# A change to a kernel

A Trainium2 kernel in raw Bass. Each change is traced through the code before it is run; then its result is given, and at the end why.

## The inputs

The reference program's inputs, by name, type and shape:

~~~text
L0_attn_a_x: float32 [4, 256, 256]
L0_attn_a_W_in: float32 [9248, 256]
L0_attn_a_conv_w: float32 [512, 1, 4]
L0_attn_a_conv_b: float32 [512]
L0_attn_a_A_log: float32 [32]
L0_attn_a_D_param: float32 [512]
L0_attn_a_dt_bias: float32 [32]
L0_attn_a_W_out: float32 [256, 512]
L0_attn_b_Wq: float32 [2048, 256]
L0_attn_b_Wk: float32 [2048, 256]
L0_attn_b_Wv: float32 [4096, 256]
L0_attn_b_Wo: float32 [256, 4096]
L0_attn_b_Wq_conv: float32 [2048, 128, 4]
L0_attn_b_bq_conv: float32 [2048]
L0_attn_b_Wk_conv: float32 [2048, 128, 4]
L0_attn_b_bk_conv: float32 [2048]
L0_attn_b_Wg: float32 [16, 256]
L0_attn_b_bg: float32 [16]
L0_attn_b_Wb: float32 [16, 256]
L0_attn_b_bb: float32 [16]
L0_ffn_gate_w: float32 [16, 256]
L0_ffn_sgate_w: float32 [1, 256]
L0_ffn_w13: float32 [16, 352, 256]
L0_ffn_w2: float32 [16, 256, 176]
L0_ffn_shared_gate_up_w: float32 [1408, 256]
L0_ffn_shared_down_w: float32 [256, 704]
~~~

## The kernel

This version passes the check below. Parts that the changes do not touch are left out, as marked.

~~~python
import math
from contextlib import ExitStack
import numpy as np
import concourse.bass as bass
from concourse import mybir
F32 = mybir.dt.float32
I32 = mybir.dt.int32
U32 = mybir.dt.uint32
FR = mybir.dt.float32r
BF16 = mybir.dt.bfloat16
ALU = mybir.AluOpType
ACT = mybir.ActivationFunctionType
AX_X = mybir.AxisListType.X
P = 128
BATCH, SEQ, DM = 4, 256, 256
TOKENS = BATCH * SEQ
KT = DM // P
CHUNK = 512
CHUNKS = TOKENS // CHUNK
SB_BASE = 16512
BLOCKS = TOKENS // P
EPS = 1e-5
MASKED = -1e30
BOUND = 80.0
A_HEADS, A_STATE, A_HD, A_TAPS = 32, 128, 16, 4
A_INNER = A_HEADS * A_HD
A_TILES = A_INNER // P
A_GROUP = P // A_HD
STEPS = A_HEADS * CHUNKS
ALL_UNITS = 2 * STEPS
PHASES = A_TILES * CHUNKS
PHASE_UNITS = ALL_UNITS // PHASES
QUAD = 4
QUAD_UNITS = 2 * QUAD
VALUE_UNIT, SUM_UNITS, GATE_UNIT, YS_UNIT, OUT_UNITS = 1, (2, 3), 4, 6, (9, 12)
T_UNIT, AWO_UNIT = 4, 14
M_RING = 16
PADDED = SEQ + A_TAPS - 1
B_HEADS, B_KD, B_V, B_TAPS = 16, 128, 256, 4
B_VT = B_V // P
PAIRS = SEQ // 2
PLANE = PAIRS + 4
EXPERTS, TOP_K, E_HIDDEN, S_HIDDEN = 16, 4, 176, 704
S_TILES = -(-S_HIDDEN // P)
HP = P // 2
LOGITS = 32
GATE_ROW = EXPERTS
MORE_TILES = 31
TILES = EXPERTS + MORE_TILES
LAST = 3
POOLED = TILES - LAST
TILE_PAIRS = TOKENS * TOP_K // P
HALF_E = E_HIDDEN // 2
E_STRIDE = KT * 2 * E_HIDDEN
ROW, ROW_ID, ROW_PR, ROW_NORM = 288, DM, DM + 1, DM + 1 + EXPERTS
DUMMY_ROWS = P
XG, YS, CHAINS, W_GROUPS = 8, 4, 2, 4
GROUP_E = EXPERTS // W_GROUPS
INIT_TILES = 8
RC_J, RC_SLOT, RC_MORE, RC_TILE, RC_W, RC_KEEP, RC_KEEP_EB, RC_AFTER, RC_ONES, RC_IDS = 0, 8, 24, 40, 72, 96, 224, 352, 480, 608
N_RC = RC_IDS
QKW, VOW, CONVW = KT * 2 * P, 2 * B_VT * DM, 2 * B_TAPS * P
TRI = 3 * P
N_CONST = 2 * P
N_APAR = A_TILES * (A_TAPS + 2) + 2
N_BPAR = 2
CHUNK_BLOCKS = CHUNK // P
HALF = SEQ // P
def build_layer(nc, xT, consts, a_vg, a_dt, a_heads, a_wo, a_par, ffn_w, router_w, route_c, moe_up, moe_down, b_qk, b_vo, b_conv,
                b_bg, b_par, out):
    ctx = ExitStack()
    with ctx:
        sems = {}
        def sem(name):
            if name not in sems:
                sems[name] = ctx.enter_context(nc.semaphore(name))
            return sems[name]
        def at_byte(name, offset, shape, dt=F32):
            return nc.alloc_sbuf_tensor_at(name, shape, dt, offset=SB_BASE + offset)
        def pair_at(name, offset, shape):
            n = 4 * math.prod(shape[1:])
            return at_byte(name + "_hi", offset, shape, FR), at_byte(name + "_lo", offset + n, shape, FR)
        x = at_byte("x", 0, [P, BLOCKS, DM])
        xn = pair_at("xn", 8192, [P, KT, TOKENS])
        const = at_byte("const", 24576, [P, N_CONST])
        ident = const[:, 0:P]
        causal = const[:, P:2 * P]
        zero_x = at_byte("zero_x", 25600, [P, CHUNK], BF16)
        zero_w = at_byte("zero_w", 26624, [P, P], BF16)
        warm = at_byte("warm", 26880, [P, 4])
        ps = ctx.enter_context(nc.psum_tensor("ps", [P, 8, CHUNK], F32))
# ... lines 92 to 97 stand in the diff
                  for f in range(2)]
        Z = 27008
        rows = at_byte("rows", Z, [P, BLOCKS, ROW])
        ln_n = rows[:, :, 0:DM]
        ln_st = at_byte("ln_st", Z + 185024, [P, BLOCKS, 6])
        ln_mv = at_byte("ln_mv", Z + 185216, [P, BLOCKS, 2])
        ln_v = at_byte("ln_v", Z + 185280, [P, BLOCKS])
        ln_s = at_byte("ln_s", Z + 185312, [P, BLOCKS])
        ln_r = at_byte("ln_r", Z + 185344, [P, BLOCKS])
        ln_t = at_byte("ln_t", Z + 185376, [P, BLOCKS])
        bmat = [pair_at(f"bmat{p}", Z + 4096 * p, [P, 2, P]) for p in range(3)]
        late = [at_byte(f"late{p}", Z + 4096 * p + 2048, [P, 2, 2, P]) for p in range(3)]
        cmat = [pair_at(f"cmat{p}", Z + 12288 + 4096 * p, [P, CHUNK]) for p in range(3)]
        e_a = at_byte("e_a", Z + 24576, [P, 2, TRI])
        m_a = at_byte("m_a", Z + 148832, [P, M_RING, TRI])
        a_vg_raw = at_byte("a_vg_raw", Z + 12288, [P, A_TILES, KT, 2, P])
        a_vg_w = pair_at("a_vg_w", Z + 20480, [P, A_TILES, KT, 2, P])
        a_dt_raw = at_byte("a_dt_raw", Z + 36864, [P, KT, P])
        a_dt_w = pair_at("a_dt_w", Z + 37888, [P, KT, P])
        ys = pair_at("ys", Z + 44032, [P, CHUNK])
        valT = at_byte("valT", Z + 48128, [P, A_TILES, TOKENS])
        gateT = at_byte("gateT", Z + 64512, [P, A_TILES, TOKENS])
        rows_a = at_byte("rows_a", Z + 80896, [P, 3, 2, SEQ])
        aw = pair_at("aw", Z + 87040, [P, A_GROUP, KT, 2, P])
        vpad = at_byte("vpad", Z + 119808, [P, A_TILES, BATCH, PADDED])
        aw_raw = at_byte("aw_raw", Z + 136384, [P, 2, KT, 2, P])
        awo_raw = at_byte("awo_raw", Z + 140480, [P, DM])
        awo = pair_at("awo", Z + 141504, [P, DM])
        yT = at_byte("yT", Z + 143552, [P, CHUNK])
        ncum_a = at_byte("ncum_a", Z + 145600, [P, BLOCKS, 32])
        apar = at_byte("apar", Z + 146624, [P, N_APAR])
        neg_a = at_byte("neg_a", Z + 146752, [P, 1])
        dec_z = at_byte("dec_z", Z + 146784, [P, SEQ])
        dec_e = at_byte("dec_e", Z + 147808, [P, SEQ])
        valz = at_byte("valz", Z + 173408, [P, 2, 2, CHUNK_BLOCKS, QUAD, 2 * A_HD])
        slot_init = at_byte("slot_init", Z + 181888, [P, ROW])
        a_conv_w = apar[:, 0:A_TILES * A_TAPS].rearrange("p (t j) -> p t j", j=A_TAPS)
        a_conv_b = apar[:, A_TILES * A_TAPS:A_TILES * (A_TAPS + 1)]
        a_d = apar[:, A_TILES * (A_TAPS + 1):A_TILES * (A_TAPS + 2)]
        a_log = apar[:, N_APAR - 2:N_APAR - 1]
        a_dt_b = apar[:, N_APAR - 1:N_APAR]
        planes = (at_byte("planes_hi", Z, [P, 2, BATCH, 3, PLANE], FR),
                  at_byte("planes_lo", Z + 38272, [P, 2, BATCH, 3, PLANE], FR))
        e_b = at_byte("e_b", Z + 12672, [P, 2, TRI])
        m_b = at_byte("m_b", Z + 15744, [P, 2, TRI])
        ms_b = pair_at("ms_b", Z + 18816, [P, 2, TRI])
        bg_z = at_byte("bg_z", Z + 12672, [P, 2, SEQ])
        bg_e = at_byte("bg_e", Z + 14720, [P, 2, SEQ])
        bg_cum = at_byte("bg_cum", Z + 16768, [P, SEQ])
        bg_ones = at_byte("bg_ones", Z + 17792, [P, SEQ])
        rows_b = at_byte("rows_b", Z + 24960, [P, CHUNKS, 2, SEQ])
        wsum = [pair_at(f"wsum{p}", Z + 29056 + 4096 * p, [P, 2, B_TAPS // 2, P]) for p in range(2)]
        ncum_b = at_byte("ncum_b", Z + 37248, [P, BLOCKS, 32])
        wbg_raw = at_byte("wbg_raw", Z + 87040, [P, KT, 2, P])
        wbg = pair_at("wbg", Z + 89088, [P, KT, 2, P])
        wqk_raw = at_byte("wqk_raw", Z + 93184, [P, KT, 2, P])
        wqk = pair_at("wqk", Z + 95232, [P, KT, 2, P])
        wvo_raw = at_byte("wvo_raw", Z + 99328, [P, 2, B_VT, DM])
        wvo = pair_at("wvo", Z + 103424, [P, 2, B_VT, DM])
        wconv_raw_all = at_byte("wconv_raw", Z + 111616, [P, CONVW + 2])
        wconv_raw = wconv_raw_all[:, 0:CONVW].rearrange("p (s j m) -> p s j m", s=2, j=B_TAPS)
        wsum_raw = at_byte("wsum_raw", Z + 115744, [P, 2, B_TAPS // 2, P])
        conv_bias = at_byte("conv_bias", Z + 117792, [P, 2, 2])
        bpar = at_byte("bpar", Z + 117824, [P, N_BPAR])
        fold = pair_at("fold", Z + 71424, [P, KT, DM])
        qsum = at_byte("qsum", Z + 75520, [P, CHUNKS, 2, PAIRS])
        q32 = at_byte("q32", Z + 50944, [P, CHUNKS, 2, 2, PAIRS])
        conv_y = at_byte("conv_y", Z + 55040, [P, CHUNKS, 2, PAIRS, 2])
        qf = [(at_byte(f"qf{p}", Z + (59136, 87040)[p], [P, CHUNKS, CHUNK]),
               at_byte(f"kf{p}", Z + 165248 + 16384 * p, [P, CHUNKS, CHUNK])) for p in range(2)]
        wconv = [pair_at(f"wconv{p}", Z + (63232, 120192)[p], [P, 2, B_TAPS, P]) for p in range(2)]
        vtok = [(at_byte("vtok0_hi", Z + 77568, [P, BLOCKS, DM], FR), at_byte("vtok0_lo", Z + 128384, [P, BLOCKS, DM], FR)),
                pair_at("vtok1", Z + 136576, [P, BLOCKS, DM])]
# ... lines 171 to 194 left out
        after = rc[:, RC_AFTER:RC_AFTER + P]
# ... lines 196 to 212 left out
        w13 = at_byte("w13", Z + 38272, [P, EXPERTS * E_STRIDE])
# ... lines 214 to 216 left out
        to_token = [at_byte(f"to_token{i}", Z + at, [P, BLOCKS, P], FR) for i, at in enumerate((9216, 13312, 4608)[:LAST])]
# ... lines 218 to 224 left out
        w2 = at_byte("w2", Z + 128000, [P, EXPERTS * E_STRIDE])
# ... lines 226 to 229 left out
        def mm3(o, w, v, first, last=True):
            nc.tensor.matmul(o, w[0], v[0], start=first, stop=False, skip_group_check=True)
            nc.tensor.matmul(o, w[0], v[1], start=False, stop=False, skip_group_check=True)
            return nc.tensor.matmul(o, w[1], v[0], start=False, stop=last, skip_group_check=True)
        def mm_hi(o, w, v, first):
            nc.tensor.matmul(o, w[0], v[0], start=first, stop=False, skip_group_check=True)
# ... lines 236 to 255 left out
        MADE = dict(warm=1, zero=2, vpad=3, early=4, qpad=8)
# ... lines 257 to 259 left out
        def x_final(eng, n, c):
            if n == 0:
                eng.wait_ge(sem(f"x_loaded{c}"), 16)
            elif n == 1:
                eng.wait_ge(sem("x_updated1"), 2 * (PHASES - CHUNKS + c) + 2)
            elif n == 3:
                eng.wait_ge(sem("x_updated3"), BATCH * (B_HEADS - 1) + 2 * c + 2)
            else:
                eng.wait_ge(sem("x_summed"), 2 * c + 2)
# ... lines 269 to 287 left out
        def keep_busy(pe, n, bank):
            for _ in range(n):
# ... lines 290 to 299 left out
        def warm_act(act, function, col=1):
            nc.scalar.activation(warm[:, col:col + 1], warm[:, 0:1], function)
# ... lines 302 to 335 left out
        def normed(eng, n, c=CHUNKS - 1):
            eng.wait_ge(sem("ln_done"), BATCH * n + 2 * c + 2)
# ... lines 338 to 342 left out
        def a_pe(pe):
            pe.wait_ge(sem("a_pro_w"), 1)
            products = A_PRODUCTS
            for n, (t, s, c) in enumerate(products):
                if n == products.index((-1, 0, 1)):
# ... lines 348 to 388 left out
        def fill_of(k):
# ... lines 390 to 393 left out
            return (g + c) * A_GROUP + FILL_AT.index(late) if late in FILL_AT and g + c < A_TILES else None
# ... lines 395 to 461 left out
        def a_phase_pe(pe, p):
            for n in range(PHASE_UNITS):
# ... lines 464 to 470 left out
                if n in OUT_UNITS and p > 0:
                    a_out_pe(pe, p - 1, OUT_UNITS.index(n), 3)
# ... lines 473 to 486 left out
        def a_act(act):
            act.wait_ge(sem("a_params"), 16)
            act.wait_ge(sem("dve_made"), MADE["vpad"])
            for n, (t, s, c) in enumerate(A_PRODUCTS):
# ... lines 491 to 611 left out
        def a_conv_dve(dve, step, t):
            dve.wait_ge(sem("a_pro_read"), 1 + max(A_PRODUCTS.index((t, 0, c)) for c in range(CHUNKS)))
# ... lines 614 to 641 left out
        def exponents_dve(e, row, ncum, b, h):
            for d in range(2):
                ins = nc.vector.scalar_tensor_tensor(e[:, d * P:(d + 1) * P], row[:, d * P:(d + 1) * P], ncum[:, 2 * b + d, bass.ds(h, 1)],
                                                     causal_ps, ALU.add, ALU.min)
            return ins
        def decays_act(e, row, ncum, b, h):
            nc.scalar.activation(e[:, 2 * P:TRI], row[:, P:SEQ], ACT.Exp, bias=ncum[:, 2 * b, bass.ds(h, 1)])
# ... lines 649 to 676 left out
        def a_phase_dve(dve, p):
            for n in range(PHASE_UNITS):
# ... lines 679 to 689 left out
                if p > 0 and n in SUM_UNITS:
                    a_sum_dve(dve, p - 1, SUM_UNITS.index(n))
                if p > 0 and n in OUT_UNITS:
                    a_out_dve(dve, p - 1, OUT_UNITS.index(n), 3)
# ... lines 694 to 768 left out
        def routed(eng, by, f, what):
            eng.wait_ge(sem(f"f_route_{by}"), dict(dve=6, act=2, pe=5)[by] * f + ROUTE[what])
        def gu_split(eng, f, i):
            if isinstance(i, int) and i < POOL_GU:
                eng.wait_ge(sem("f_gu_split"), POOL_GU * f + i + 1)
            else:
                eng.wait_ge(sem("f_gu_split_dve"), (S_TILES - POOL_GU) * f + i - POOL_GU + 1)
        def d_split(eng, f, i):
            if isinstance(i, int) and i < POOL_D:
                eng.wait_ge(sem("f_d_split"), POOL_D * f + i + 1)
            else:
                eng.wait_ge(sem("f_d_split_dve"), (S_TILES - POOL_D) * f + i - POOL_D + 1)
# ... lines 781 to 822 left out
                f_down_pe(pe, f, i - 1)
            f_down_pe(pe, f, S_TILES - 1)
            f_experts_pe(pe, f)
        def f_up_part_pe(pe, p, c, s):
            for k in range(KT):
                ins = mm3(ps[:, 2 * s + c, :], at(fgu, slice(None), p, k, s), at(xn, slice(None), k, cols(c)), k == 0, k == KT - 1)
            return ins
        def f_up_pe(pe, f, i, chunks=range(CHUNKS)):
            first = isinstance(i, int) and i == 0
            gu_split(pe, f, i)
            for c in chunks:
                if not first:
                    pe.wait_ge(sem("f_h"), HIDDENS * f + 2 * i + c - 1)
                for s in range(1 if i == S_TILES - 1 else 2):
                    ins = f_up_part_pe(pe, i % 2, c, s)
                ins.then_inc(sem("f_up_done"), 1)
        def f_down_pe(pe, f, i, chunks=range(CHUNKS)):
            p = i % 2
            d_split(pe, f, i)
            for c in chunks:
                pe.wait_ge(sem("f_h_split"), HIDDENS * f + 2 * i + c + 1)
                for t in range(CHUNK_BLOCKS):
                    ins = mm3(ps[:, 4 + 2 * c + t // 2, t % 2 * DM:(t % 2 + 1) * DM], at(fh, slice(None), p, block_of(c, t)),
                              at(fd, slice(None), p), i == 0 and t % 2 == 0, i == S_TILES - 1)
                ins.then_inc(sem("f_down_done"), 1)
        def f_experts_pe(pe, f):
            at_w = [None] * 3
            for t in range(-1, TILES + 2):
                if t + 1 < TILES:
                    e_turn_pe(pe, f, t + 1)
                if 0 <= t < TILES:
                    if t >= EXPERTS:
                        if t == EXPERTS:
                            routed(pe, "dve", f, "w_at")
                        at_w[t % 3] = pe.value_load(w_at_i[0:1, t - EXPERTS:t - EXPERTS + 1], min_val=0,
                                                    max_val=(EXPERTS - 1) * E_STRIDE)
                    e_up_pe(pe, f, t, at_w)
                if 0 <= t - 1 < TILES:
                    e_turn_h_pe(pe, f, t - 1)
                if 0 <= t - 2:
                    if t - 2 == TILES - 1:
                        e_last_pe(pe, f, 0)
                    e_down_pe(pe, f, t - 2, at_w)
            for i in range(1, LAST):
                e_last_pe(pe, f, i)
        def e_last_pe(pe, f, i):
            pe.wait_ge(sem("e_last_dve"), (CHUNKS + 1) * LAST * f + CHUNKS * LAST + i + 1)
            for b in range(BLOCKS):
                for part in range(2):
                    ins = nc.tensor.matmul(ps[:, b // 2, b % 2 * DM:(b % 2 + 1) * DM], to_token[i][:, b], y_last[part][:, i],
                                           start=i == 0 and part == 0 and b % 2 == 0, stop=i == LAST - 1 and part == 1,
                                           skip_group_check=True)
                if i == LAST - 1 and b % CHUNK_BLOCKS == CHUNK_BLOCKS - 1:
                    ins.then_inc(sem("f_route_pe"), 1)
        def e_turn_pe(pe, f, t):
            loaded(pe, f, t)
            if t < 2:
                pe.wait_ge(sem("f_h"), HIDDENS * (f + 1))
            else:
                pe.wait_ge(sem("e_xT"), TILES * f + t - 1)
            for k in range(KT):
                ins = nc.tensor.transpose(ps[:, t % 2, k * P:(k + 1) * P], xg[:, t % XG, k * P:(k + 1) * P], ident)
            ins.then_inc(sem("e_turned"), 1)
        def loaded(eng, f, t):
            eng.wait_ge(sem(f"xg_loaded{t % XG_SEMS}"), 16 * (XG_LOADS[t % XG_SEMS] * f + t // XG_SEMS + 1))
        XG_SEMS = 4
        XG_LOADS = [len(range(s, TILES, XG_SEMS)) for s in range(XG_SEMS)]
        def weights_of(w, t, at_w, first, width):
            if t < EXPERTS:
                return w[:, t * E_STRIDE + first:t * E_STRIDE + first + width]
            return w[:, first:][:, bass.ds(at_w[t % 3], width)]
        def e_up_pe(pe, f, t, at_w):
            pe.wait_ge(sem("e_xT"), TILES * f + t + 1)
# ... lines 896 to 902 stand in the diff
                                       start=k == 0, stop=k == KT - 1, skip_group_check=True)
            ins.then_inc(sem("e_up"), 1)
        def e_turn_h_pe(pe, f, t):
            pe.wait_ge(sem("e_h"), TILES * f + t + 1)
            if t < 2:
                pe.wait_ge(sem("f_shared"), BLOCKS * (f + 1))
            else:
                pe.wait_ge(sem("e_hT"), TILES * f + t - 1)
            for j in range(2):
                ins = nc.tensor.transpose(ps[0:HALF_E, 4 + t % 2, j * P:(j + 1) * P],
                                          e_h[:, t % 2, j * HALF_E:(j + 1) * HALF_E], ident)
            ins.then_inc(sem("e_turned_h"), 1)
        def e_down_pe(pe, f, t, at_w):
            pe.wait_ge(sem("e_hT"), TILES * f + t + 1)
            if t >= 2:
                pe.wait_ge(sem("e_y"), TILES * f + t - 1)
            if t - 2 >= POOLED:
                pe.wait_ge(sem("e_last_dve"), (CHUNKS + 1) * LAST * f + CHUNKS * LAST + t - 2 - POOLED + 1)
            for j in range(2):
                ins = nc.tensor.matmul(ps[:, 6 + t % 2, 0:DM], e_hT[0:HALF_E, t % 2, j],
                                       weights_of(w2[0:HALF_E], t, at_w, j * DM, DM),
                                       start=j == 0, stop=j == 1, skip_group_check=True)
            ins.then_inc(sem("e_down"), 1)
# ... lines 926 to 942 stand in the diff
            f_silu_act(act, f, 0, 1)
# ... lines 944 to 951 stand in the diff
                for c in range(CHUNKS):
                    f_hi_act(act, f, i, c)
                if i + 1 < S_TILES:
# ... lines 955 to 960 stand in the diff
                    e_xT_act(act, f, t + 1)
                if 0 <= t < TILES:
                    e_silu_act(act, f, t)
                if 0 <= t - 2:
                    e_y_act(act, f, t - 2)
                if f == 0 and t == POOLED - 3:
                    b_prepare_act(act)
        def e_xT_act(act, f, t):
            act.wait_ge(sem("e_turned"), TILES * f + t + 1)
            if t >= 2:
                act.wait_ge(sem("e_up"), TILES * f + t - 1)
            nc.scalar.copy(e_xT[:, t % 2], ps[:, t % 2, 0:KT * P].rearrange("p (k m) -> p k m", k=KT)).then_inc(sem("e_xT"), 1)
        def e_silu_act(act, f, t):
            act.wait_ge(sem("e_up"), TILES * f + t + 1)
            if t >= 2:
                act.wait_ge(sem("e_h"), TILES * f + t - 1)
            nc.scalar.activation(e_s[:, t % 2], ps[:, 2 + t % 2, 0:E_HIDDEN], ACT.Silu).then_inc(sem("e_silu"), 1)
        def e_y_act(act, f, t):
            act.wait_ge(sem("e_down"), TILES * f + t + 1)
            if t >= POOLED:
                nc.scalar.copy(y_last[0][:, t - POOLED], ps[:, 6 + t % 2, 0:DM]).then_inc(sem("e_y"), 1)
                return
            if t >= YS:
                added(act, f, t - YS)
            nc.scalar.copy(e_y[:, t % YS], ps[:, 6 + t % 2, 0:DM]).then_inc(sem("e_y"), 1)
        CHAIN = [len(range(q, POOLED, CHAINS)) for q in range(CHAINS)]
        ENDED = [t % CHAINS for t in range(POOLED - CHAINS, POOLED)]
        def added(eng, f, t):
            eng.wait_ge(sem(f"e_added{t % CHAINS}"), 16 * (CHAIN[t % CHAINS] * f + t // CHAINS + 1))
        def f_lgT_act(act, f, c):
            act.wait_ge(sem("f_logits"), CHUNKS * f + c + 1)
            nc.scalar.copy(lgT[0:LOGITS, cols(c)], ps[0:LOGITS, 4 + c, :]).then_inc(sem("f_lgT"), 1)
        def f_silu_act(act, f, i, c):
            act.wait_ge(sem("f_up_done"), HIDDENS * f + 2 * i + c + 1)
            nc.scalar.activation(f_s[f_rows(i), c], ps[0:HP if i == S_TILES - 1 else P, c, :], ACT.Silu).then_inc(sem("f_silu"), 1)
        def f_rows(i):
            return slice(HP, P) if i == S_TILES - 1 else slice(0, P)
        def f_hi_act(act, f, i, c):
            act.wait_ge(sem("f_h"), HIDDENS * f + 2 * i + c + 1)
            split_hi(at(fh, f_rows(i), i % 2, cols(c)), f_h[f_rows(i), c], "f_h_hi")
        def f_prepare_act(act, f):
            act.wait_ge(sem("f_rw_loaded"), 16 * f + 16)
            split_hi(at(rw, slice(None)), rw_raw[:], "f_rw_hi")
            f_up_weights_act(act, f, 0)
        def f_prepare_rest_act(act, f):
            f_up_weights_act(act, f, 1)
            split_hi(at(fd, slice(None), 0), raw_d(0), "f_d_hi")
        def f_up_weights_act(act, f, i):
            act.wait_ge(sem(f"f_w_loaded{i % 2}"), 16 * (S_TILES // 2 * f + i // 2 + 1))
            split_hi(at(fgu, slice(None), i % 2), raw_gu(i % 2), "f_gu_hi")
        def f_down_weights_act(act, f, i):
            if i >= 2:
                act.wait_ge(sem("f_down_done"), HIDDENS * f + 2 * (i - 1))
            split_hi(at(fd, slice(None), i % 2), raw_d(i % 2), "f_d_hi")
        def raw_gu(p):
            return fw_raw[:, p, 0:KT * 2 * P].rearrange("p (k s m) -> p k s m", k=KT, s=2)
        def raw_d(p):
            return fw_raw[:, p, KT * 2 * P:]
        def f_pool(pool, n, f):
            split_lo(pool, at(rw, slice(None)), rw_raw[:], "f_rw_hi", f + 1, "f_rw")
            if f == 1:
                pool.wait_ge(sem("ln_norm"), BLOCKS * n + CHUNK_BLOCKS)
            f_split_gu_pool(pool, f, 0)
            f_split_gu_pool(pool, f, 1)
            f_split_d_pool(pool, f, 0)
            normed(pool, n)
            nc.gpsimd.memset(rows[:, :, ROW_NORM + 1:], 0.0)
            nc.gpsimd.tensor_copy(rows[:].bitcast(I32)[:, :, ROW_ID], tokid[:]).then_inc(sem("pool_made"), 1)
            pool.wait_ge(sem("pool_made"), POOL_MADE["ids"] + f)
            pool.wait_ge(sem("slots_ready"), 16 * len(INITS))
            for i, k in enumerate(reversed(range(TOP_K))):
                for b in range(BLOCKS):
                    if i == 0 and b % CHUNK_BLOCKS == 0:
# ... lines 1034 to 1039 stand in the diff
                    added(pool, f, t - CHAINS)
                nc.gpsimd.indirect_dma_start(sums_d[f][t % CHAINS],
                                             bass.IndirectOffsetOnAxis(ap=xg[:, t % XG, ROW_ID:ROW_ID + 1].bitcast(U32), axis=0),
                                             e_y[:, t % YS], None, compute_op=ALU.add).then_inc(sem(f"e_added{t % CHAINS}"), 16)
        def f_split_gu_pool(pool, f, i):
            split_lo(pool, at(fgu, slice(None), i % 2), raw_gu(i % 2), "f_gu_hi", S_TILES * f + i + 1, "f_gu_split")
        def f_split_d_pool(pool, f, i):
            split_lo(pool, at(fd, slice(None), i % 2), raw_d(i % 2), "f_d_hi", S_TILES * f + i + 1, "f_d_split")
        def f_split_gu_dve(dve, f, i):
            dve.wait_ge(sem("f_gu_hi"), S_TILES * f + i + 1)
            nc.vector.tensor_tensor(fgu[1][:, i % 2], raw_gu(i % 2), f32(fgu[0][:, i % 2]), ALU.subtract
                                    ).then_inc(sem("f_gu_split_dve"), 1)
        def f_split_d_dve(dve, f, i):
            dve.wait_ge(sem("f_d_hi"), S_TILES * f + i + 1)
            nc.vector.tensor_tensor(fd[1][:, i % 2], raw_d(i % 2), f32(fd[0][:, i % 2]), ALU.subtract
                                    ).then_inc(sem("f_d_split_dve"), 1)
        def f_first_dve(dve, f):
            f_h_dve(dve, f, 0, 0)
            dve.wait_ge(sem("f_lgT"), CHUNKS * f + 1)
            dve.wait_ge(sem("f_logits"), CHUNKS * f + 2)
            nc.vector.tensor_copy(lgT[0:LOGITS, cols(1)], ps[0:LOGITS, 5, :]).then_inc(sem("f_lgT"), 1)
        def f_dve(dve, n, f):
            step = stepper(dve)
            f_lo_dve(dve, f, 0, 0)
            routed(dve, "pe", f, "lg_T")
            lg = ps[:, ROUTE_BANK, 0:BLOCKS * LOGITS].rearrange("p (i e) -> p i e", e=LOGITS)
            f_choose_dve(dve, f, lg, step)
            f_h_dve(dve, f, 0, 1)
            f_slots_dve(dve, f, step)
            f_lo_dve(dve, f, 0, 1)
            f_h_dve(dve, f, 1, 0)
            f_split_gu_dve(dve, f, 2)
            f_split_d_dve(dve, f, 1)
            f_lo_dve(dve, f, 1, 0)
            f_h_dve(dve, f, 1, 1)
            f_lo_dve(dve, f, 1, 1)
            f_split_d_dve(dve, f, 2)
            f_split_gu_dve(dve, f, 3)
            f_tiles_dve(dve, f, step)
            routed(dve, "act", f, "sg")
            step(nc.vector.tensor_scalar(sg[:], sg[:], 1.0, None, ALU.add))
            step(nc.vector.reciprocal(sg[:], sg[:]))
            for i in range(2, S_TILES):
                for c in range(CHUNKS):
                    f_h_dve(dve, f, i, c)
                    f_lo_dve(dve, f, i, c)
                if i + 1 < S_TILES:
                    f_split_d_dve(dve, f, i + 1)
                if i + 2 < S_TILES:
                    f_split_gu_dve(dve, f, i + 2)
            for b in range(BLOCKS):
                dve.wait_ge(sem("f_down_done"), HIDDENS * f + 2 * (S_TILES - 1) + b // CHUNK_BLOCKS + 1)
                nc.vector.scalar_tensor_tensor(x[:, b], ps[:, 4 + b // 2, b % 2 * DM:(b % 2 + 1) * DM], sg[:, b:b + 1], x[:, b],
                                               ALU.mult, ALU.add).then_inc(sem("f_shared"), 1)
            for t in range(TILES + 1):
                if 0 <= t - 1:
                    e_hT_dve(dve, f, t - 1)
                if t < TILES:
                    e_h_dve(dve, f, t)
                if t - TOKEN_TILE in range(CHUNKS * LAST):
                    to_token_dve(dve, f, (t - TOKEN_TILE) // CHUNKS, (t - TOKEN_TILE) % CHUNKS)
                if f == 0 and t in B_SPLITS:
                    b_prepare_dve(dve, B_SPLITS.index(t))
                if t - 2 >= POOLED:
                    y_last_dve(dve, f, t - 2)
            y_last_dve(dve, f, TILES - 1)
        TOKEN_TILE = TILES - CHUNKS * LAST
        B_SPLITS = (POOLED - 2, POOLED - 1, POOLED)
        def to_token_dve(dve, f, i, c):
            if c == 0:
                if i == 0:
                    dve.wait_ge(sem("rc_loaded"), 32 * f + 32)
                loaded(dve, f, POOLED + i)
# ... lines 1113 to 1139 left out
        def e_hT_dve(dve, f, t):
# ... lines 1141 to 1143 left out
            nc.vector.tensor_copy(e_hT[0:HALF_E, t % 2], ps[0:HALF_E, 4 + t % 2, 0:2 * P].rearrange("p (j m) -> p j m", j=2)
                                  ).then_inc(sem("e_hT"), 1)
        def f_last_dve(dve, n, f, i, c):
            dve.wait_ge(sem(f"sum{i}_loaded{c}"), 16 * (f + 1))
            for b in range(2 * c, 2 * c + 2):
                ins = nc.vector.tensor_tensor(of_batch_x(b), of_batch_x(b), sums[:, ENDED[i], HALF * b:HALF * (b + 1)], ALU.add)
                if i == CHAINS - 1:
                    ins.then_inc(sem("x_summed"), 1)
            if i < CHAINS - 1:
                dve_step(dve, ins)
        R_WIDE = [P, BLOCKS, EXPERTS]
        R_TILES = [P, MORE_TILES, EXPERTS]
        def f_choose_dve(dve, f, lg, step):
            logits = lg[:, :, 0:EXPERTS]
            for b in range(BLOCKS):
                ins = nc.vector.max(out=r_top[:, b], in_=lg[:, b, 0:EXPERTS])
            step(ins)
            most, least = (r_top[:, :, k:k + 1].broadcast_to(R_WIDE) for k in (0, TOP_K - 1))
            nc.vector.tensor_tensor(r_gt[:], logits, least, ALU.is_gt)
            nc.vector.tensor_tensor(r_eq[:], logits, least, ALU.is_equal)
            nc.vector.tensor_scalar(sg[:], lg[:, :, GATE_ROW], -1.0, SIGMOID_BOUND, ALU.mult, ALU.min)
            nc.vector.tensor_tensor(pr[:], logits, most, ALU.subtract).then_inc(sem("f_route_dve"), 1)
            routed(dve, "dve", f, "shift")
            dve.wait_ge(sem("rc_loaded"), 32 * f + 16)
            nc.vector.tensor_reduce(r_cnt[:], r_gt[:], AX_X, ALU.add)
            step(nc.vector.tensor_tensor_scan(flat(r_before), r_keep, flat(r_eq), 0.0, ALU.mult, ALU.add))
            step(nc.vector.tensor_tensor(r_before[:], r_before[:], r_cnt[:, :, None].broadcast_to(R_WIDE), ALU.add))
            step(nc.vector.scalar_tensor_tensor(r_eq[:], r_before[:], TOP_K + 0.5, r_eq[:], ALU.is_lt, ALU.mult))
            step(nc.vector.tensor_tensor(mask, r_gt[:], r_eq[:], ALU.add))
            nc.vector.tensor_tensor_scan(flat(sofar), keep_eb, flat(mask_eb), 0.0, ALU.mult, ALU.add).then_inc(sem("f_route_dve"), 1)
            routed(dve, "act", f, "exp")
            step(nc.vector.tensor_reduce(r_sum[:], pr[:], AX_X, ALU.add))
            nc.vector.reciprocal(rows[:, :, ROW_NORM], r_sum[:])
            nc.vector.tensor_tensor(rows[:, :, ROW_PR:ROW_PR + EXPERTS], pr[:], mask, ALU.mult)
        def f_slots_dve(dve, f, step):
            ranks = ps[:, ROUTE_BANK, RANKS].rearrange("p (b e) -> p b e", e=EXPERTS)
            over_wide = [P, EXPERTS, 7]
            routed(dve, "pe", f, "counts")
            step(nc.vector.tensor_tensor(over[:], ps[:, COUNT_BANK, COUNTS][:, :, None].broadcast_to(over_wide),
                                         rc[:, None, RC_J:RC_J + 7].broadcast_to(over_wide), ALU.is_gt))
            step(nc.vector.tensor_reduce(more[:], over[:], AX_X, ALU.add))
            step(nc.vector.tensor_tensor_scan(more_end[:], ones[:, 0:EXPERTS], more[:], 0.0, ALU.mult, ALU.add))
            step(nc.vector.tensor_tensor(more_at[:], more_end[:], more[:], ALU.subtract))
            step(nc.vector.scalar_tensor_tensor(more_slot[:], more_at[:], float(P), rc[:, RC_MORE:RC_MORE + EXPERTS],
                                                ALU.mult, ALU.add))
            routed(dve, "pe", f, "ranks")
            nc.vector.tensor_tensor(slot[:], ranks, rc[:, None, RC_SLOT:RC_SLOT + EXPERTS].broadcast_to(R_WIDE), ALU.add)
            nc.vector.scalar_tensor_tensor(over_at[:], ranks, P + 0.5, more_slot[:, None, :].broadcast_to(R_WIDE),
                                           ALU.is_gt, ALU.mult).then_inc(sem("f_route_dve"), 1)
            routed(dve, "dve", f, "ranks_read")
            step(nc.vector.tensor_tensor(slot[:], slot[:], over_at[:], ALU.add))
            step(nc.vector.tensor_tensor(slot[:], slot[:], mask, ALU.mult))
            for c in range(CHUNKS):
                half = slice(c * CHUNK_BLOCKS, (c + 1) * CHUNK_BLOCKS)
                for b in range(c * CHUNK_BLOCKS, (c + 1) * CHUNK_BLOCKS):
                    ins = nc.vector.max(out=slot_top[:, b], in_=slot[:, b])
                step(ins)
                nc.vector.tensor_scalar(slot4_i[:, half], slot_top[:, half, 0:TOP_K], -1.0, None, ALU.add
                                        ).then_inc(sem("f_route_dve"), 1)
        def f_tiles_dve(dve, f, step):
            j = rc[:, RC_TILE:RC_TILE + MORE_TILES, None].broadcast_to(R_TILES)
            nc.vector.tensor_tensor(one_a[:], j, more_at[:, None, :].broadcast_to(R_TILES), ALU.is_ge)
            step(nc.vector.tensor_tensor(one_b[:], j, more_end[:, None, :].broadcast_to(R_TILES), ALU.is_lt))
            step(nc.vector.tensor_tensor(one_hot[:], one_a[:], one_b[:], ALU.mult))
            step(nc.vector.tensor_tensor(one_a[:], one_hot[:], rc[:, None, RC_W:RC_W + EXPERTS].broadcast_to(R_TILES), ALU.mult))
            step(nc.vector.tensor_reduce(w_at[:], one_a[:], AX_X, ALU.add))
            nc.vector.tensor_copy(w_at_i[:], w_at[:]).then_inc(sem("f_route_dve"), 1)
        def flat(t):
            return t[:].rearrange("p i e -> p (i e)")
        def f_h_dve(dve, f, i, c):
            dve.wait_ge(sem("f_silu"), HIDDENS * f + 2 * i + c + 1)
            r = f_rows(i)
            nc.vector.tensor_tensor(f_h[r, c], f_s[r, c], ps[r, c if i == S_TILES - 1 else 2 + c, :], ALU.mult).then_inc(sem("f_h"), 1)
        def f_lo_dve(dve, f, i, c):
            dve.wait_ge(sem("f_h_hi"), HIDDENS * f + 2 * i + c + 1)
# ... lines 1219 to 1224 stand in the diff
        B_EARLY = (18, 24, 30, 36)
        def f_sp(sp, n, f):
            if f == 0:
                sp.wait_ge(sem("a_conv"), A_TILES)
            else:
                sp.wait_ge(sem("b_conv_done"), 4 * B_HEADS)
            sp.dma_start(rw_raw[:], router_w).then_inc(sem("f_rw_loaded"), 16)
            for i in range(2):
                f_tile_sp(sp, i)
            sp.wait_ge(sem("ln_norm"), BLOCKS * (n + 1))
            sp.dma_start(rc[:], route_c[:, 0:N_RC]).then_inc(sem("rc_loaded"), 16)
            for i in range(2, S_TILES):
                gu_split(sp, f, i - 2)
                d_split(sp, f, i - 2)
# ... lines 1239 to 1244 stand in the diff
                if t >= XG_SEMS:
                    loaded(sp, f, t - XG_SEMS)
                sp.dma_start(xg[:, t % XG], slots_d[f][t * P:(t + 1) * P, :]).then_inc(sem(f"xg_loaded{t % XG_SEMS}"), 16)
                if t == IDS_TILE:
                    sp.dma_start(ids[:], route_c[:, RC_IDS:].rearrange("p (b t) -> p b t", b=BLOCKS)).then_inc(sem("rc_loaded"), 16)
                if f == 0 and t in B_EARLY:
                    b_first_sp(sp, B_EARLY.index(t))
            sp.wait_ge(sem("e_up"), TILES * (f + 1))
            for i, q in enumerate(ENDED):
                added(sp, f, POOLED - CHAINS + i)
                for c in range(CHUNKS):
                    sp.dma_start(sums[:, q, c * CHUNK_BLOCKS:(c + 1) * CHUNK_BLOCKS],
                                 sums_d[f][q][c * CHUNK:(c + 1) * CHUNK, :].rearrange("(p b) m -> p b m", p=P)
                                 ).then_inc(sem(f"sum{i}_loaded{c}"), 16)
        def b_first_pe(pe, c):
            pe.wait_ge(sem("b_bg_w"), 1)
            pe.wait_ge(sem("ln_hi"), BATCH * 2 + 2 * c + 2)
            for s in range(2):
                for k in range(KT):
                    mm_hi(ps[:, 4 + 2 * c + s, :], at(wbg, slice(None), k, s), at(xn, slice(None), k, cols(c)), k == 0)
            normed(pe, 2, c)
            for s in range(2):
                for k in range(KT):
                    ins = mm_lo(ps[:, 4 + 2 * c + s, :], at(wbg, slice(None), k, s), at(xn, slice(None), k, cols(c)), k == KT - 1)
            ins.then_inc(sem("b_bg_done"), 1)
        def b_pe(pe):
            b_make_pe(pe, 0, 0, B_MAKE[:-1])
            pe.wait_ge(sem("decay_dve"), DECAY["b_cum"])
            cum_transpose_pe(bg_cum, 7).then_inc(sem("decay_pe"), 1)
            b_make_pe(pe, 0, 0, B_MAKE[-1:])
            with pe.Fori(0, B_HEADS // 2 - 1) as h2:
                b_head_pe(pe, 2 * h2, 0, False)
                b_head_pe(pe, 2 * h2 + 1, 1, False)
            b_head_pe(pe, B_HEADS - 2, 0, False)
            b_head_pe(pe, B_HEADS - 1, 1, True)
        B_MAKE = ("fold", "qk0", "qk1", "values", "conv0", "conv1")
        FOLD_BANK = 3
        def b_bank(pe, h, slot):
            first = isinstance(h, int) and h == 0
            if slot < 2:
                if not first:
                    pe.wait_ge(sem("b_conv_y"), 4 * h - 1)
            elif slot < 4:
                pe.wait_ge(sem("q_read"), 4 * h + slot - 1)
            elif first and slot == 7:
                pe.wait_ge(sem("b_bg_read"), 2 * BATCH)
            elif slot < 6 if first else slot >= 6:
                pe.wait_ge(sem("q_read"), 4 * h + 3 + slot % 2)
            return b_slot(h, slot)
        def b_slot(h, slot):
            first = isinstance(h, int) and h == 0
            return ps[:, ((1, 0, 1, 0) + ((1, 0, 3, 5) if first else (6, 7, 1, 0)))[slot], :]
        def b_make_pe(pe, h, p, parts):
            for part in parts:
                if part == "fold":
                    pe.wait_ge(sem("wvo_split"), h + 1)
                    if not (isinstance(h, int) and h == 0):
                        pe.wait_ge(sem("v_split"), 4 * h)
                    o = ps[:, FOLD_BANK, :]
                    for k in range(KT):
                        for d in range(B_VT):
                            ins = mm3(o[:, k * DM:(k + 1) * DM], at(wvo, slice(None), 0, d, slice(k * P, (k + 1) * P)),
                                      at(wvo, slice(None), 1, d), k == 0 and d == 0, k == KT - 1 and d == B_VT - 1)
                    ins.then_inc(sem("b_fold_done"), 1)
                elif part in ("qk0", "qk1"):
                    s = int(part[-1])
                    if s == 0:
                        pe.wait_ge(sem("wqk_split"), h + 1)
                    for c in range(CHUNKS):
                        o = b_bank(pe, h, 2 * s + c)
                        for k in range(KT):
                            ins = mm3(o, at(wqk, slice(None), k, s), at(xn, slice(None), k, cols(c)), k == 0, k == KT - 1)
# ... lines 1317 to 1348 left out
        def b_conv_pe(p, s, c):
            a, b, cc = conv_banks(c)
            def inputs(plane, first, n):
                return at(planes, slice(None), s, slice(2 * c, 2 * c + 2), plane, slice(first, first + n))
# ... lines 1353 to 1764 left out
        def _(sp):
# ... lines 1766 to 1777 left out
        def _(pool):
# ... lines 1779 to 1783 left out
        def _(act):
            act.wait_ge(sem("dve_made"), MADE["warm"])
# ... lines 1786 to 1822 left out
        def _(dve):
            nc.vector.memset(warm[:], 1.0).then_inc(sem("dve_made"), 1)
# ... lines 1825 to 1859 left out
        def _(pe):
# ... lines 1861 to 1885 left out
def _route_constants():
# ... lines 1887 to 1891 left out
    c[RC_W:RC_W + EXPERTS] = E_STRIDE * np.arange(EXPERTS)
# ... lines 1893 to 1902 left out
def _layout(i):
# ... lines 1904 to 1927 left out
    down = np.zeros((HALF_E, EXPERTS, E_STRIDE), np.float32)
    down[:, :, :2 * DM] = i["L0_ffn_w2"].reshape(EXPERTS, DM, 2, HALF_E).transpose(3, 0, 2, 1).reshape(HALF_E, EXPERTS, 2 * DM)
# ... lines 1930 to 1937 left out
    return dict(
# ... lines 1939 to 1948 left out
        moe_up=c(up).reshape(P, EXPERTS * E_STRIDE),
        moe_down=c(down).reshape(HALF_E, EXPERTS * E_STRIDE),
# ... lines 1951 to 1966 left out
~~~

## The check

Each version is built for the chip and then run in the instruction-level simulator with its race detector on. The run must end, and the outputs must be finite and agree with the reference within bounds. A version can fail by a data race, a semaphore race, a deadlock, NaN or inf, wrong values, a read of memory that it has not written, or a refusal by the build. The simulator fills memory that was never written with NaN and refuses most reads of bytes that still belong to an earlier tile.

## Change 1, to the kernel above

~~~diff
--- before.py
+++ after.py
@@ -92,6 +92,7 @@
         causal_ps = ps[:, 2, TRI:CHUNK]
         a_rows_d = nc.dram_tensor("a_rows_d", (P, SEQ), F32, kind="Internal").ap()
         b_rows_d = nc.dram_tensor("b_rows_d", (P, SEQ), F32, kind="Internal").ap()
+        pace = at_byte("pace", 26896, [P, 1])
         tokid = at_byte("tokid", 26944, [P, BLOCKS], I32)
         slots_d = [nc.dram_tensor(f"slots_d{f}", (TILES * P, ROW), F32, kind="Internal").ap() for f in range(2)]
         sums_d = [[nc.dram_tensor(f"sums_d{f}{q}", (TOKENS + DUMMY_ROWS, DM), F32, kind="Internal").ap() for q in range(CHAINS)]
@@ -896,7 +897,7 @@
             if t >= 2:
                 pe.wait_ge(sem("e_h"), TILES * f + t - 1)
             if t < EXPERTS and t % GROUP_E == 0:
-                pe.wait_ge(sem(f"w_loaded{t // GROUP_E}"), 32 * (f + 1))
+                pe.wait_ge(sem(f"w_loaded{t // GROUP_E}"), 32 * W_LOADS[t // GROUP_E] * (f + 1))
             for k in range(KT):
                 ins = nc.tensor.matmul(ps[:, 2 + t % 2, 0:2 * E_HIDDEN], e_xT[:, t % 2, k],
                                        weights_of(w13, t, at_w, k * 2 * E_HIDDEN, 2 * E_HIDDEN),
@@ -926,17 +927,18 @@
         def f_first_act(act, f):
             f_lgT_act(act, f, 0)
             warm_act(act, ACT.Silu, 2)
-        def f_w_act(act, g):
+        W_LOADS = [GROUP_E // n for n in (GROUP_E, GROUP_E, 1, 1)]
+        def f_weights(eng, first, n):
             def down_of(w):
                 return w[:, span].rearrange("p (e m) -> p e m", m=E_STRIDE)[:, :, 0:2 * DM]
-            span = slice(g * GROUP_E * E_STRIDE, (g + 1) * GROUP_E * E_STRIDE)
-            act.dma_start(w13[:, span], moe_up[:, span]).then_inc(sem(f"w_loaded{g}"), 16)
-            act.dma_start(down_of(w2[0:HALF_E]), down_of(moe_down)).then_inc(sem(f"w_loaded{g}"), 16)
+            span, loaded_sem = slice(first * E_STRIDE, (first + n) * E_STRIDE), sem(f"w_loaded{first // GROUP_E}")
+            eng.dma_start(w13[:, span], moe_up[:, span]).then_inc(loaded_sem, 16)
+            eng.dma_start(down_of(w2[0:HALF_E]), down_of(moe_down)).then_inc(loaded_sem, 16)
         def f_act(act, n, f):
             f_silu_act(act, f, 0, 0)
             f_hi_act(act, f, 0, 0)
             warm_act(act, ACT.Exp, 3)
-            f_w_act(act, 0)
+            f_weights(act, 0, GROUP_E)
             routed(act, "dve", f, "shift")
             nc.scalar.activation(pr[:], pr[:], ACT.Exp).then_inc(sem("f_route_act"), 1)
             nc.scalar.activation(sg[:], sg[:], ACT.Exp).then_inc(sem("f_route_act"), 1)
@@ -944,8 +946,6 @@
             f_hi_act(act, f, 0, 1)
             f_up_weights_act(act, f, 2)
             f_down_weights_act(act, f, 1)
-            for g in range(1, W_GROUPS):
-                f_w_act(act, g)
             for i in range(1, S_TILES):
                 for c in range(CHUNKS):
                     f_silu_act(act, f, i, c)
@@ -955,6 +955,8 @@
                     f_down_weights_act(act, f, i + 1)
                 if i + 2 < S_TILES:
                     f_up_weights_act(act, f, i + 2)
+                if i == 1:
+                    f_weights(act, GROUP_E, GROUP_E)
             routed(act, "dve", f, "w_at")
             for t in range(-1, TILES + 2):
                 if t + 1 < TILES:
@@ -1034,6 +1036,8 @@
                         routed(pool, "dve", f, f"slots{b // CHUNK_BLOCKS}")
                     nc.gpsimd.indirect_dma_start(slots_d[f], bass.IndirectOffsetOnAxis(ap=slot4_i[:, b, k:k + 1], axis=0),
                                                  rows[:, b, :], None).then_inc(sem(f"slots_stored{i}"), 16)
+                    if (i, b) in PACED:
+                        nc.gpsimd.memset(pace[0:32], 0.0).then_inc(sem("paced"), 1)
             for t in range(POOLED):
                 pool.wait_ge(sem("e_y"), TILES * f + t + 1)
                 if t >= CHAINS:
@@ -1219,6 +1223,7 @@
             r = f_rows(i)
             nc.vector.tensor_tensor(fh[1][r, i % 2, cols(c)], f_h[r, c], f32(fh[0][r, i % 2, cols(c)]),
                                     ALU.subtract).then_inc(sem("f_h_split"), 1)
+        PACED = [(1, 3), (1, 6), (2, 1), (2, 4), (2, 7), (3, 1), (3, 4), (3, 7)]
         def f_tile_sp(sp, i):
             sp.dma_start(fw_raw[:, i % 2], ffn_w[i * P:(i + 1) * P, :]).then_inc(sem(f"f_w_loaded{i % 2}"), 16)
         IDS_TILE = 12
@@ -1239,6 +1244,10 @@
                 f_tile_sp(sp, i)
             for t in range(TILES):
                 if t < TOP_K:
+                    for j, (choice, _) in enumerate(PACED):
+                        if choice == t:
+                            sp.wait_ge(sem("paced"), len(PACED) * f + j + 1)
+                            f_weights(sp, 2 * GROUP_E + j, 1)
                     sp.wait_ge(sem(f"slots_stored{t}"), 16 * BLOCKS * (f + 1))
                 if t >= XG:
                     added(sp, f, t - XG)
~~~

### Trace

1. Hunks, in order.
 - New SBUF tensor `pace`, offset 26896, [P, 1] fp32.
 - `e_up_pe`: the wait on `w_loaded{g}` becomes `32 * W_LOADS[g] * (f + 1)`.
 - `f_w_act(act, g)` becomes `f_weights(eng, first, n)`, with any engine and any run of experts. `W_LOADS` is new.
 - `f_act`: group 0 is loaded at the same place. The loop over groups 1 to 3 is removed. Group 1 is issued after the `i == 1` pass.
 - `f_pool`: a memset of `pace[0:32]` with `paced` += 1 after eight of the slot stores.
 - `PACED`: eight (i, b) pairs.
 - `f_sp`: for t < 4, waits on `paced` and issues one-expert loads of experts 8 to 15, before the wait on `slots_stored{t}`.

2. Bytes of `pace`. `zero_w` is 128 bf16 = 256 bytes, 26624 to 26880. `warm` is 4 fp32, 26880 to 26896. `pace` takes 26896 to 26900, and `tokid` begins at 26944. With `SB_BASE` 16512 the start is 43408, a multiple of 4, which the Trainium skill's SBUF page asks of an fp32 operand. Other printed offsets are multiples of 32 and this one is not. No printed line demands that, and the skill states element alignment only. Nothing reads `pace`, so no unwritten byte is consumed.

3. The memset operand. `pace[0:32]` is 32 partitions by one element in SBUF, on GpSimd, which may write SBUF. Eight memsets per f write the same bytes. Could two of them conflict? Each Q7 core owns fixed partitions (0 to 15 and 16 to 31 here) and starts instruction N+1 after its share of N, as the GPSIMD page says, so the same core rewrites the same partitions in order. The cross-core stale-read warning concerns reads of another core's partitions, and there are none here.

4. Counting `W_LOADS`. `GROUP_E` = 16 // 4 = 4, and `[GROUP_E // n for n in (4, 4, 1, 1)]` gives [1, 1, 4, 4]. Group 0: one call, two DMAs, 32 per f. Group 1: one call `f_weights(act, 4, 4)`, `first // GROUP_E` = 1, 32 per f. Group 2: SP calls with `first` = 8, 9, 10, 11, all on `w_loaded2`, 4 × 32 = 128. Group 3: 12 to 15 on `w_loaded3`, 128. The PE waits at t = 0, 4, 8, 12 for 32, 32, 128, 128 at f = 0 and for twice that at f = 1. Counts agree.

5. Can a partial set of increments meet the group wait? Eight DMAs now share `w_loaded2` in one f. The DMA page warns about a wait below the total of what is in flight. The wait here is for the full 128, which nothing short of all eight completions can reach. Could an f = 1 load add early to an f = 0 wait? SP issues it only after `paced` >= 9, from Pool's f = 1 stores, which follow `routed(pool, "dve", 1, ...)`; DVE reaches that after its f = 0 expert tiles, whose `e_hT` and `e_h` work consumes PE results after the f = 0 wait. Ordered.

6. `paced` by hand. Pool runs i = 0..3, b = 0..7. The pairs are met in exactly list order: (1,3), (1,6), (2,1), (2,4), (2,7), (3,1), (3,4), (3,7). So increment j+1 comes from entry j, eight per f. SP at t = 0 finds none and waits on `slots_stored0`. At t = 1: j = 0, 1, waits 1 and 2, loads experts 8 and 9. At t = 2: j = 2, 3, 4, waits 3, 4, 5, experts 10 to 12. At t = 3: j = 5, 6, 7, waits 6, 7, 8, experts 13 to 15. At f = 1 the waits are 9 to 16. One engine increments, one waits, and thresholds only rise.

7. Deadlock. Does Pool need something from SP while SP waits on `paced`? Within the store loop Pool waits on `routed(... slots ...)` at i = 0 only. That needs DVE through `f_slots_dve`, which needs `rc` (issued by SP before its tile loop) and PE results. SP reaches t = 1 after `for i in range(2, S_TILES)`, whose splits come from Pool work ahead of the stores or from DVE and ACT. DVE's later splits wait on `f_gu_hi` and `f_d_hi`, and ACT's chain does not wait on `paced` or on `xg`. The PE needs experts 8 and up only at t = 8, while SP issues them before the tile 3 load, and `added` is first awaited at t = `XG` = 8, after them. No cycle appears.

8. Removed block on ACT. The waits that go with it are those on `w_loaded1..3`, covered in step 4. Group 1 now follows `f_up_weights_act(act, f, 3)`, since `i + 2 < S_TILES` with `S_TILES` = 6. The PE meets `w_loaded1` at t = 4 of the experts, after all shared tiles, so nothing ACT awaits before that issue depends on it.

9. The aliased bytes, the riskiest place. `w13` is 16 × 704 × 4 = 45056 bytes, Z+38272 to Z+83328; `w2` is Z+128000 to Z+173056. Experts 8 to 15 cover about Z+60800 to Z+83328 and Z+150528 to Z+173056. At f = 0 that was `valT`, `gateT`, `rows_a`, `m_a`. At f = 1 it was `planes_lo`, `fold`, `qsum`, `vtok` and more. The old order came from the waits that ACT had passed before it issued the loads, and now SP issues. What orders SP after those users? SP waits on `paced`; the memset follows Pool's wait on slots; DVE signals slots after `f_choose_dve`, `f_h_dve(0, 1)` and `f_slots_dve`. Those wait on `f_lgT` and the exp from ACT and on the logits, counts and ranks from PE. Thus all four engines have passed their previous phase, and Pool itself is in order. On the DVE side this is later than the old point, which needed only `f_h` of (0, 1).

10. Could shared-expert or routing scratch overlap these bytes while still live? Lines 214 to 216, 218 to 224 and 226 to 229 are left out. The old issue point was already unordered with `f_slots_dve` and everything after, over the same bytes, while the new point is later still on DVE. The window for a conflict shrinks rather than grows.

11. Later overwriters. `fold`, which reuses these bytes, follows PE's `e_up` or later signals, and PE waits for both full counts at t = 8 and t = 12. `e_down_pe` reads `w2` for expert t after `e_up_pe` of t on the same engine. Tiles past 15 pick any expert, after all four waits.

12. Access patterns for n = 1. `w13[:, span]` is [128, 704]. `down_of` gives [88, 1, 704] cut to [88, 1, 512], equal on both sides, with contiguous runs. `span` is bound before `down_of` is called. `W_LOADS` and `PACED` are bound before any engine body runs. HWDGE issue from SP is legal for a plain copy.

13. Weighing. Counts, order and shapes close. The riskiest access is the SP write into the upper halves of `w13` and `w2`, closed by `sp.wait_ge(sem("paced"), len(PACED) * f + j + 1)` through the DVE slots signal. What remains is the offset that is not a multiple of 32, the one extra semaphore and the unseen lines. The forecast is that the version passes.

Verdict before the run: it passes the check (chance of passing: 85 in 100).

### Result

The version was refused by the build.

~~~text
AssertionError: SBUF tensor pace_56 offset=43408 not aligned to 32
  line 1973, in kernel: build_layer(nc, *args, out)
  line 95, in build_layer: pace = at_byte("pace", 26896, [P, 1])
  line 79, in at_byte: return nc.alloc_sbuf_tensor_at(name, shape, dt, offset=SB_BASE + offset)
~~~

## Trying a fix

The build refuses the new line `pace = at_byte("pace", 26896, [P, 1])`. `at_byte` adds `SB_BASE`: 16512 + 26896 = 43408, and 43408 = 32 × 1356 + 16, so the start is 16 bytes off the 32-byte grid that the message names. Step 2 noticed the odd offset but took 4-byte alignment to be enough. The base is 32 × 516, so the relative offset itself must be a multiple of 32. A repair can supply such an offset over free bytes. `warm` ends at 26896 and `tokid` begins at 26944; the only multiple of 32 between them is 26912. It leaves `pace` its own 32-byte slot, so no other tensor has to move. The change places no other tensor.

~~~diff
--- before.py
+++ after.py
@@ -93,5 +93,5 @@
         a_rows_d = nc.dram_tensor("a_rows_d", (P, SEQ), F32, kind="Internal").ap()
         b_rows_d = nc.dram_tensor("b_rows_d", (P, SEQ), F32, kind="Internal").ap()
-        pace = at_byte("pace", 26896, [P, 1])
+        pace = at_byte("pace", 26912, [P, 1])
         tokid = at_byte("tokid", 26944, [P, BLOCKS], I32)
         slots_d = [nc.dram_tensor(f"slots_d{f}", (TILES * P, ROW), F32, kind="Internal").ap() for f in range(2)]
~~~

The start becomes 43424 = 32 × 1357, and `pace` occupies 26912 to 26916. Even padded to 32 bytes it ends at 26944, where `tokid` begins, so nothing overlaps. The memset and the `paced` counts are untouched. The remaining risk is a fault that the refusal hid: a race of the SP loads with scratch declared on left-out lines, or of the repeated memsets. The ordering through the slot signals makes that unlikely. Chance of passing: 87 in 100.

The patched version failed with a data race.

~~~text
RaceCondition: Single-core race (core 0)
WRITE(pace_56) without proper synchronization with prior op WRITE(pace_56) which is Pool instruction #83, but this WRITE is only synchronized with Pool instructions through #70.
Prior Instruction I-1059 :  PL Memset out=[dt.float32@pace_56_set:[[1, 32], [1, 1]]] mode=Const constant=0  update:S[paced]++1
Current Instruction I-1069 :  PL Memset out=[dt.float32@pace_56_set:[[1, 32], [1, 1]]] mode=Const constant=0  update:S[paced]++1
~~~

### A second try, on top of the first

The first cause was right and its fault is gone: `pace` is placed and the kernel runs. A second fault, which the refusal hid, now shows. Every hit of `if (i, b) in PACED:` writes the same 32 partitions of `pace` on Pool. Prior and current instruction, I-1059 and I-1069, are two of these memsets. The prior write is Pool instruction #83, but the current one is synchronized only through #70. Each raises `paced`, yet only SP waits on it; between the slot stores nothing makes Pool wait for its own memset. Step 3 relied on the cores' order, which the race detector does not take as synchronization. A repair can supply a Pool wait on `paced` after each memset. Separate columns would still be rewritten at `f` = 1.

~~~diff
--- before.py
+++ after.py
@@ -1039,4 +1039,5 @@
                     if (i, b) in PACED:
                         nc.gpsimd.memset(pace[0:32], 0.0).then_inc(sem("paced"), 1)
+                        pool.wait_ge(sem("paced"), len(PACED) * f + PACED.index((i, b)) + 1)
             for t in range(POOLED):
                 pool.wait_ge(sem("e_y"), TILES * f + t + 1)
~~~

Pool waits for 1 to 8 at `f` = 0 and 9 to 16 at `f` = 1, each the count its own latest memset brings, so every next memset follows the previous completion. The wait needs no other engine, hence no deadlock, and each later increment is ordered after it. SP's thresholds stay. What remains is a race of the moved weight loads with bytes declared on left-out lines, which the early stop may have hidden. Chance of passing: 85 in 100.

The patched version passed the check.

The pass confirms the offset and the wait together; the refusal's end after the first try tested the offset alone, and the patched version was not run on a chip. The new offset cures the refusal. The added wait only quiets the race detector: every memset writes the same zeros to the same partitions and nothing reads `pace`, so no value depends on that order. It also orders more than the detector needs, since a wait just before the next memset would do. "The ordering through the slot signals" joins no two memsets of one `f`, because Pool waits for the slots at `i == 0` only and every memset comes later. Separate columns would be rewritten at `f` = 1, as the second try says, but that is no ground against them: SP issues its last loads on `w_loaded3` after `paced` reaches 8, PE waits for all of them at tile 12, and Pool waits for `e_y` of that tile before `f` = 1.

## Why change 1 failed

The deciding rule is the builder's, as the assertion states it: an SBUF tensor placed by hand must start on a 32-byte grid. Before the change the layout kept to it.

The second rule is the race detector's: two Pool writes of one address need a wait or an explicit drain between them, because issue order alone is not counted. Before the change these memsets did not exist.

On a chip. The build refuses this version, so no program exists and nothing reaches a chip.

The trace in hindsight. Step 2 reached the right place and closed it wrongly. It dismissed the odd offset with "No printed line demands that", taking element alignment from the SBUF page as the whole rule, although that page's rule is one for the operands of instructions and the refusal comes from the builder's allocation.

The printed layout pointed to a 32-byte grid. `neg_a` holds one fp32 at `Z + 146752`, yet `dec_z` starts 32 bytes later, at `Z + 146784`. `conv_bias` holds 16 bytes at `Z + 117792`, and `bpar` starts 32 bytes later, at `Z + 117824`. Step 13 listed the offset as a residual doubt but did not let it decide the forecast.

Step 3 asked the right question about the eight memsets and stopped too soon. Its account of the cores explains why the bytes would come out right, but the check includes a race detector, and the step looked for no wait between the writes.

Step 9 errs in one name: `planes_lo` takes 2 × 4 × 3 × 132 × 4 = 12672 bytes from Z+38272, ending at Z+50944, below Z+60800, so experts 8 to 15 do not overlap it. `fold`, `qsum`, `vtok0_hi` and the low half of `vtok1` do overlap; `vtok0_lo` and the high half of `vtok1` end below Z+150528 and do not.

To carry over. When a change places a new SBUF tensor at a hand-chosen byte offset through `alloc_sbuf_tensor_at`, add the base and divide by 32. A lone departure from a spacing that every neighbour keeps deserves to count against the build, even where element alignment holds. When the new tensor is written repeatedly, look also for a wait that orders the writes, direct or through other engines, even where one engine issues them all.
